# A change to a kernel

A Trainium2 kernel in raw Bass. Each change is traced through the code before it is run; then its result is given, and at the end why.

## The inputs

From the reference program:

~~~python
kernel_name = 'mk_gnn_ffn_d4_gnn_r16_f70b1a'
~~~

The reference program's inputs, by name, type and shape:

~~~text
x: float32 [3125, 256]
src: int32 [103125]
dst: int32 [103125]
edge_attr_64: float32 [103125, 64]
edge_type_8: int32 [103125]
edge_weight: float32 [103125]
node_type_4: int32 [3125]
L0_gnn_w: float32 [256, 256]
L0_gnn_b: float32 [256]
L0_ffn_sW1: float32 [256, 256]
L0_ffn_sb1: float32 [256]
L0_ffn_sW2: float32 [256, 128]
L0_ffn_sb2: float32 [128]
L0_ffn_sW3: float32 [128, 256]
L0_ffn_sb3: float32 [256]
L0_ffn_eW1: float32 [4, 256, 128]
L0_ffn_eb1: float32 [4, 128]
L0_ffn_eW2: float32 [4, 128, 64]
L0_ffn_eb2: float32 [4, 64]
L0_ffn_eW3: float32 [4, 64, 256]
L0_ffn_eb3: float32 [4, 256]
L0_ffn_gW: float32 [256, 4]
L0_ffn_gb: float32 [4]
L1_gnn_k_linears: float32 [4, 256, 256]
L1_gnn_q_linears: float32 [4, 256, 256]
L1_gnn_v_linears: float32 [4, 256, 256]
L1_gnn_a_linears: float32 [4, 256, 256]
L1_gnn_relation_att: float32 [8, 4, 64, 64]
L1_gnn_relation_msg: float32 [8, 4, 64, 64]
L1_gnn_relation_pri: float32 [8, 4]
L1_gnn_skip: float32 [4]
L1_ffn_gamma: float32 [256]
L1_ffn_beta: float32 [256]
L1_ffn_Wr: float32 [256, 8]
L1_ffn_br: float32 [8]
L1_ffn_W1: float32 [8, 256, 512]
L1_ffn_b1: float32 [8, 512]
L1_ffn_W2: float32 [8, 512, 256]
L1_ffn_b2: float32 [8, 256]
L2_gnn_Wq: float32 [256, 256]
L2_gnn_Wk: float32 [256, 256]
L2_gnn_Wv: float32 [256, 256]
L2_gnn_W1: float32 [64, 256]
L2_gnn_b1: float32 [256]
L2_gnn_W2: float32 [256, 8]
L2_gnn_b2: float32 [8]
L2_gnn_Wo: float32 [256, 256]
L2_gnn_bo: float32 [256]
L2_ffn_Wr: float32 [256, 8]
L2_ffn_br: float32 [8]
L2_ffn_ln_g: float32 [8, 256]
L2_ffn_ln_b: float32 [8, 256]
L2_ffn_W1: float32 [8, 256, 1024]
L2_ffn_b1: float32 [8, 1024]
L2_ffn_W2: float32 [8, 1024, 256]
L2_ffn_b2: float32 [8, 256]
L3_gnn_W: float32 [256, 256]
L3_gnn_a_src: float32 [256]
L3_gnn_a_dst: float32 [256]
L3_gnn_bias: float32 [256]
L3_ffn_Wr: float32 [256, 8]
L3_ffn_br: float32 [8]
L3_ffn_W1: float32 [8, 256, 256]
L3_ffn_b1: float32 [8, 256]
L3_ffn_g1: float32 [8, 256]
L3_ffn_be1: float32 [8, 256]
L3_ffn_m1: float32 [8, 256]
L3_ffn_v1: float32 [8, 256]
L3_ffn_W2: float32 [8, 256, 256]
L3_ffn_b2: float32 [8, 256]
L3_ffn_g2: float32 [8, 256]
L3_ffn_be2: float32 [8, 256]
L3_ffn_m2: float32 [8, 256]
L3_ffn_v2: float32 [8, 256]
L3_ffn_Wo: float32 [8, 256, 256]
L3_ffn_bo: float32 [8, 256]
~~~

## The kernel

This version passes the check below. Parts that the changes do not touch are left out, as marked.

~~~python
from contextlib import ExitStack
import numpy as np
import concourse.bass as bass
from concourse import mybir
F32 = mybir.dt.float32
BF16 = mybir.dt.bfloat16
I32 = mybir.dt.int32
ACT = mybir.ActivationFunctionType
ALU = mybir.AluOpType
AX = mybir.AxisListType
P = 128
NODES, EDGES, D = 3125, 103125, 256
KK = D // P
TILES = -(-NODES // P)
NPAD = TILES * P
# ... lines 16 to 18 left out
BATCH = 13
BATCHES = CHUNKS // BATCH
PAIRS = [(j, min(2, BATCH - j)) for j in range(0, BATCH, 2)]
UNROLL = 5
GROUP = UNROLL * P
HALF = GROUP // 2
BLOCK = 2 * P
# ... lines 26 to 28 left out
RUN = 2
SLOT_BATCH, SLOT_UNIT = 16, 8
SLOTS = 864
SLOT_BATCHES = SLOTS // SLOT_BATCH
# ... lines 33 to 36 left out
GATHERED = P + 1
RECORDS = 1 + EPAD + P
EDGE_ROWS = -(-CHUNKS // P)
class Kernel:
    def __init__(self, nc, a):
# ... lines 42 to 50 stand in the diff
        return Phase(self)
class Phase:
    def __init__(self, k):
# ... lines 54 to 64 left out
    def sb(self, name, shape, dt=F32):
        return self.stack.enter_context(self.nc.sbuf_tensor(self._name(name), shape, dt))
    def ps(self, name, shape, dt=F32):
        return self.stack.enter_context(self.nc.psum_tensor(self._name(name), shape, dt))
    def sem(self, name):
        s = self.nc.alloc_semaphore(self._name(name))
        self.sems.append(s)
        return s
class Chain:
    def __init__(self, eng, sem):
        self.eng, self.sem, self.n, self.base = eng, sem, 0, 0
    def __call__(self, ins):
        self.n += 1
        ins.then_inc(self.sem, 1)
        self.eng.wait_ge(self.sem, self.base + self.n)
def hot_by(eng, k, out, values, width):
    shape = [P, BATCH, width]
    return eng.tensor_tensor(out, k.lane_iota[:, 0:width].unsqueeze(1).to_broadcast(shape),
                             values.unsqueeze(2).to_broadcast(shape), ALU.is_equal)
def setup(k):
# ... lines 85 to 88 left out
    k.lane_iota = nc.alloc_sbuf_tensor("lane_iota", [P, P], F32)
    k.lane_col = nc.alloc_sbuf_tensor("lane_col", [P, 1], F32)
    places = SLOT_ROWS * P
    k.slot_rel = nc.dram_tensor("slot_rel", [1, places * P], BF16, kind="Internal").ap()
    k.slot_pens = [nc.dram_tensor(f"slot_pen_{n}", [1, places * P], F32, kind="Internal").ap()
                   for n in ("same", "first", "last")]
    k.batch_links = nc.dram_tensor("batch_links", [places // SLOT_BATCH, LINKS], F32, kind="Internal").ap()
    k.slot_starts = nc.dram_tensor("slot_starts", [1, places], I32, kind="Internal").ap()
    k.slot_src, k.slot_typed = (nc.dram_tensor(n, [P, SLOTS], I32, kind="Internal").ap() for n in ("slot_src", "slot_typed"))
# ... lines 98 to 106 left out
def edge_records(k, records):
    nc, a = k.nc, k.a
    R = EDGE_ROWS
    spans = [(r, r * P, min(P, CHUNKS - r * P)) for r in range(R)]
    with k.phase() as ph:
# ... lines 112 to 115 left out
        turned = [ph.ps(f"turned{r}", [P, 512]) for r in range(R)]
        type_in, loaded, made, typed = (ph.sem(n) for n in ("type_in", "loaded", "made", "typed"))
        full, filled, stored, padded = (ph.sem(n) for n in ("full", "filled", "stored", "padded"))
        with nc.Block() as block:
            @block.sync
            def _(sp):
# ... lines 122 to 127 left out
                sp.dma_start(records[0:1, :], outer[0:1, :]).then_inc(stored, 16)
                sp.dma_start(records[1 + EPAD:1 + EPAD + P, :], outer[:, :]).then_inc(stored, 16)
                sp.wait_ge(filled, 1)
                for r, c, m in spans:
                    rows = records[1 + c * P:1 + (c + m) * P, :].rearrange("(c e) f -> c (e f)", e=P)
                    sp.dma_start(rows, fields[0:m, r, :, :].rearrange("p e f -> p (e f)")).then_inc(stored, 16)
                sp.wait_ge(stored, 16 * (2 + R))
            @block.gpsimd
            def _(pool):
                pool.memset(outer[:, :], 0).then_inc(padded, 1)
                pool.wait_ge(padded, 1)
                pool.memset(outer[:, 1:2], NO_NODE).then_inc(padded, 1)
                pool.memset(fields[:, :, :, :], 0).then_inc(made, 1)
# ... lines 141 to 153 left out
            def _(pe):
                pe.wait_ge(typed, 1)
                for r, c, m in spans:
                    pe.transpose(turned[r][0:m, 0:P], etype_f[:, c:c + m], k.ident[:, :]).then_inc(full, 1)
def align_edges(k):
    nc, a = k.nc, k.a
    Q, T = SLOT_ROWS, TILES
# ... lines 161 to 166 left out
    with k.phase() as ph:
# ... lines 168 to 177 left out
        nodes = ph.sb("nodes", [P, Q, GATHERED])
# ... lines 179 to 185 left out
        turned = [ph.ps(f"turned{q}", [P, 512]) for q in range(4)]
        consts, counted, summed, chained = (ph.sem(n) for n in ("consts", "counted", "summed", "chained"))
# ... lines 188 to 190 left out
        with nc.Block() as block:
# ... lines 192 to 203 left out
            def _(dve):
# ... lines 205 to 266 left out
                B = SLOT_BATCH
# ... lines 268 to 321 left out
def clear_rows(eng, tables, zeros, cleared):
    per_dma, n = zeros.shape[1] // D, 0
    for table in tables:
        for at in range(0, table.shape[0], P * per_dma):
            rows = min(per_dma, (table.shape[0] - at) // P)
            eng.dma_start(table[at:at + P * rows, :].rearrange("(p r) d -> p (r d)", p=P), zeros[:, 0:rows * D]
                          ).then_inc(cleared, 16)
            n += 1
            eng.wait_ge(cleared, 16 * n)
# ... lines 331 to 338 left out
        self.res = ph.sb("edge_res", [P, 2, JOB])
# ... lines 340 to 344 left out
        self.stored = [ph.sem(f"edge_stored{u}") for u in range(2)]
# ... lines 346 to 358 left out
    def load(self, sp, b, u):
        for h in range(2):
            edges = bass.ds(b * (JOBS * JOB) + h * (2 * JOB), 2 * JOB)
            sp.dma_start(self.attr[h * 64:(h + 1) * 64, u, :], self.k.a["attr"][:, edges]).then_inc(self.attr_in[u], 16)
    def store(self, sp, b, u):
        sp.wait_ge(self.r_out, b + 2)
        for q in range(JOBS):
            edges = bass.ds(b * (JOBS * JOB) + q * JOB, JOB)
            sp.dma_start(self.k.edge_bias[:, edges], self.res[q * QUAD:q * QUAD + 8, u, :]).then_inc(self.stored[u], 16)
# ... lines 368 to 407 left out
        hot_lane = ph.sb("hot_lane", [P, 2, BATCH, P], BF16)
# ... lines 409 to 416 left out
        zeros, zeroed, cleared = ph.sb("zeros", [P, 8 * D]), ph.sem("zeroed"), ph.sem("cleared")
# ... lines 418 to 542 left out
        counted, aggregated, rooted, done = (ph.sem(n) for n in ("counted", "aggregated", "rooted", "done"))
# ... lines 544 to 549 left out
                def _(sp):
                    sp.dma_start(gb[:, 0, :], gamma.to_broadcast([P, D])).then_inc(loaded, 16)
                    sp.dma_start(gb[:, 1, :], beta.to_broadcast([P, D])).then_inc(loaded, 16)
# ... lines 553 to 578 left out
            def _(act):
                act.wait_ge(rooted, 1)
                act.activation(std[:, :], std[:, :], ACT.Sqrt).then_inc(rooted, 1)
                act.wait_ge(rooted, 4)
                for t in range(split_at, TILES):
                    act.activation(out[:, t, :], src[:, t, :], ACT.Identity, bias=shift[:, t:t + 1],
                                   scale=std[:, t:t + 1]).then_inc(done, 1)
def node_tiles(k, ph, src, width, load, rhs, evacuate, store=None, stores=0, xT=None, links=0,
               stage_width=None):
    nc = k.nc
    ring = ph.sb("tile_ring", [P, UNROLL, D])
# ... lines 590 to 592 left out
    turned = [ph.ps(f"turned{i}", [P, 512]) for i in range(8 - 3 * banks)]
# ... lines 594 to 597 left out
    stored = [ph.sem(f"stored{u}") for u in range(UNROLL)]
# ... lines 599 to 628 left out
            def _(pool):
                with pool.Fori(0, bodies) as i:
                    for u in range(UNROLL):
                        t = i * UNROLL + u
                        pool.wait_ge(ringT_full, t + 1)
                        pool.tensor_copy(xT[:, :, bass.ds(t * P, P)], ringT[:, u, :, :]).then_inc(kept, 1)
# ... lines 635 to 672 left out
SUM_COPIES = 5
# ... lines 674 to 682 left out
        lane = ph.sb("lane", [P, 1])
        before = ph.sb("before", [P, 2, BATCH])
        junk = ph.sb("junk", [P, BATCH, P])
        target = ph.sb("target", [P, 2, BATCH], I32)
# ... lines 687 to 693 left out
        consts = ph.sem("consts")
# ... lines 695 to 816 left out
        xn = ph.sb("xn", [P, TILES, D])
        normalize(k, k.x, xn)
        w = ph.sb("gcn_w", [P, KK, D])
        def load(sp, sem):
            sp.dma_start(w[:, :, :], a["L0_gnn_w"]).then_inc(sem, 16)
            return 16
        def evacuate(dve, t, product, stage, step):
            return dve.tensor_scalar(stage, product[:, 0, 0:D], k.dinv[:, bass.ds(t, 1)], None, ALU.mult)
        def store(sp, t, stage, sem):
            sp.dma_start(table[bass.ds(t * P, P), :], stage).then_inc(sem, 16)
# ... lines 827 to 830 left out
        parts = ph.sb("parts", [P, SUM_COPIES, TILES, D])
        bias = ph.sb("gcn_bias", [P, D])
        loaded, chained = ph.sem("loaded"), ph.sem("chained")
        GROUPS = TILES // UNROLL
# ... lines 835 to 837 left out
            def _(sp):
                sp.dma_start(bias[:, :], a["L0_gnn_b"].to_broadcast([P, D])).then_inc(loaded, 16)
                for g in range(GROUPS):
                    rows = slice(g * GROUP, (g + 1) * GROUP)
                    for m in range(SUM_COPIES):
                        sp.dma_start(parts[:, m, g * UNROLL:(g + 1) * UNROLL, :],
                                     copies[m][rows, :].rearrange("(t p) d -> p t d", p=P)).then_inc(parts_in[g], 16)
# ... lines 845 to 858 left out
def gate_weights(k, logits, gates, experts, kind, bias=None, chosen=None):
    nc = k.nc
    E = experts
    shape = [P, TILES, E]
# ... lines 863 to 869 left out
        loaded, consts, chained, exps, exp_in = (ph.sem(n) for n in ("loaded", "consts", "chained", "exps", "exp_in"))
# ... lines 871 to 873 left out
            def _(sp):
                sp.dma_start(br[:, :], bias.to_broadcast([P, E])).then_inc(loaded, 16)
            @block.gpsimd
            def _(pool):
                pool.memset(low[:, :, :], 1.0).then_inc(consts, 1)
                pool.wait_ge(consts, 1)
                pool.affine_select(out=low[:, :, :], in_=low[:, :, :], compare_op=ALU.is_gt, fill=0.0,
                                   base=0, pattern=[[1, E], [-1, E]], channel_multiplier=0).then_inc(consts, 1)
            @block.scalar
            def _(act):
                for n in range(n_exp):
                    act.wait_ge(exp_in, n + 1)
                    act.activation(work[:, :, :], work[:, :, :], ACT.Exp).then_inc(exps, 1)
# ... lines 887 to 945 left out
def mixture(k, xT, spec, weights, out_bias, act_func, bias, scale=None, gates=None):
# ... lines 947 to 949 left out
    SLOTS = 4 if J % 4 == 0 else 3
    slots = min(2, E)
    GROUPS = TILES // UNROLL
    with k.phase() as ph:
        w = ph.sb("expert_w", [P, slots, spec.columns])
        hidden = [ph.sb(f"hidden{l}", [P, -(-n // P), GROUP]) for l, n in enumerate(spec.dims[1:-1])]
        b_out = ph.sb("out_bias", [P, E, D])
# ... lines 957 to 959 left out
        units = [ph.ps(f"unit{i}", [P, 512]) for i in range(SLOTS)]
# ... lines 961 to 963 left out
        unit_full, unit_out, out_full, out_out, chained = (ph.sem(n) for n in (
# ... lines 965 to 975 left out
        with nc.Block() as block:
            @block.sync
            def _(sp):
                sp.dma_start(b_out[:, :, :], out_bias.rearrange("o (e d) -> o e d", e=E).to_broadcast([P, E, D])
                             ).then_inc(bias_in, 16)
                def load(e, s, pair):
                    sp.wait_ge(out_full, e * TILES)
                    sp.dma_start(w[:, s, :], weights[bass.ds(e, 1), :, :].rearrange("o p c -> (o p) c")
                                 ).then_inc(w_in[s], 16)
                experts(sp, load)
# ... lines 986 to 1009 left out
            def _(pe):
                pe.sem_inc(out_full, TILES)
                def expert(e, s, pair):
                    pe.wait_ge(w_in[s], pair * 16 + 16)
                    pe.sem_inc(started, 1)
                    def group(g, n):
                        for j in range(J):
# ... lines 1017 to 1020 left out
                            for kk in range(K):
                                rows = min(P, spec.dims[l] - kk * P)
# ... lines 1023 to 1032 left out
                        L = len(spec.dims) - 2
                        K = -(-spec.dims[L] // P)
                        for u in range(UNROLL):
                            pe.wait_ge(out_out, n * UNROLL + u)
                            for kk in range(K):
                                rows = min(P, spec.dims[L] - kk * P)
# ... lines 1039 to 1047 left out
            def _(dve):
                dve.sem_inc(out_out, 1)
                dve.wait_ge(bias_in, 16)
                def expert(e, s, pair):
                    def group(g, n):
                        for u in range(UNROLL):
# ... lines 1054 to 1056 left out
                            dve.wait_ge(out_out, n * UNROLL + (u + 1))
# ... lines 1058 to 1070 left out
                            ins.then_inc(out_out, 1)
                    groups(dve, e, group)
                experts(dve, expert)
class Dispatch:
    def __init__(self, k, ph, experts, hidden, affine):
        self.experts, self.hidden, self.affine = experts, hidden, affine
        self.blocks = (2 * NPAD + experts * (BLOCK - 1)) // BLOCK
        assert self.blocks % 2 == 0
        self.chunks = hidden // P
# ... lines 1080 to 1094 stand in the diff
        before_me, ones = ph.sb("before_me", [P, P]), ph.sb("ones", [P, P])
        block_no = ph.sb("block_no", [P, NB])
        rank, ends = ph.sb("rank", [P, E, TILES]), ph.sb("ends", [P, E, TILES + 1])
        blocks, block_end, first = (ph.sb(n, [P, E]) for n in ("blocks", "block_end", "first"))
        blocks_i = ph.sb("blocks_i", [P, E], I32)
# ... lines 1100 to 1129 stand in the diff
                    step(dve.tensor_tensor_scan(ends[:, e, 1:TILES + 1], ones[:, 0:TILES], tiles_ps[:, :, e], 0.0,
                                                ALU.mult, ALU.add))
                step(dve.tensor_tensor(rank[:, :, :], ends[:, :, 0:TILES], lanes_ps[:, :, :].rearrange("p t e -> p e t"),
                                       ALU.add))
                step(dve.tensor_scalar(blocks[:, :], ends[:, :, TILES], float(BLOCK - 1), None, ALU.add))
# ... lines 1135 to 1139 left out
                step(dve.scalar_tensor_tensor(rank[:, :, :], first[:, :].unsqueeze(2).to_broadcast([P, E, TILES]),
                                              float(BLOCK), rank[:, :, :], ALU.mult, ALU.add))
                took = chosen[:, :, :].rearrange("p t e -> p e t")
                step(dve.tensor_scalar(work[:, :, :], took, -1.0, -float(2 ** 20), ALU.add, ALU.mult))
                step(dve.tensor_tensor(work[:, :, :], work[:, :, :], rank[:, :, :], ALU.add))
# ... lines 1145 to 1151 stand in the diff
                    step(dve.tensor_tensor(work[:, :, :], work[:, :, :], gates[:, :, :].rearrange("p t e -> p e t"), ALU.mult))
                    step(dve.tensor_reduce(d.gates[:, n, :], work[:, :, :].rearrange(by_tile), AX.X, ALU.add))
                step(dve.tensor_tensor(passed[:, :, :], block_no[:, :].unsqueeze(2).to_broadcast([P, NB, E]),
                                       block_end[:, :].unsqueeze(1).to_broadcast([P, NB, E]), ALU.is_ge))
# ... lines 1156 to 1162 stand in the diff
    with k.phase() as ph:
        w1, w2 = ph.sb("first_part", [P, 2, d.columns]), ph.sb("second_part", [P, E, C * D])
        b2 = ph.sb("out_bias", [P, E, D])
        rows = ph.sb("rows", [P, 2, 2, D])
        xT = ph.sb("xT", [P, KK, BLOCK])
        hid = ph.sb("hidden", [P, C, BLOCK])
        res = ph.sb("results", [P, 2, 2, D])
        t_ps = ph.ps("turned", [P, KK, BLOCK])
        units = [ph.ps(f"unit{n}", [P, 512]) for n in range(UNITS)]
        outs = [ph.ps(f"out{h}", [P, 512]) for h in range(2)]
        w1_in = [ph.sem(f"first_part_in{u}") for u in range(2)]
        rows_in = [ph.sem(f"rows_in{u}") for u in range(2)]
# ... lines 1175 to 1181 stand in the diff
        def blocks(eng, body):
            with eng.Fori(0, NB // 2 - 1) as i:
                for u in range(2):
                    body(i * 2 + u, u, i, True)
            for u in range(2):
                body(NB - 2 + u, u, NB // 2 - 1, u == 0)
        with nc.Block() as block:
            @block.sync
            def _(sp):
# ... lines 1191 to 1198 stand in the diff
                sp.dma_start(b2[:, :, :], out_bias.rearrange("o (e d) -> o e d", e=E).to_broadcast([P, E, D])
# ... lines 1200 to 1228 stand in the diff
                                               k.ident[:, :])
                    ins.then_inc(turned, 1)
                def compute(s, u, turn, more):
                    pe.wait_ge(xT_full, s + 1)
                    pe.wait_ge(w1_in[u], turn * 16 + 16)
# ... lines 1234 to 1244 left out
                    for h in range(2):
                        pe.wait_ge(out_out, s * 2 + (h + 1))
# ... lines 1247 to 1253 left out
            def _(act):
                act.sem_inc(unit_out, UNITS - 1)
                def hidden(s, u, turn, more):
                    act.wait_ge(out_full, s * 2 + 4)
                    for c in range(C):
                        act.wait_ge(unit_full, s * C + (c + 1))
                        act.activation(hid[:, c, :], units[c % UNITS][:, 0:BLOCK], ACT.Gelu,
                                       bias=w1[:, u, d.bias_at + c:d.bias_at + c + 1]).then_inc(unit_out, 1)
                blocks(act, hidden)
            @block.vector
            def _(dve):
                reg = dve.alloc_register(ph._name("expert"))
                dve.sem_inc(out_out, 2)
                dve.wait_ge(w2_in, 16 * (1 + E))
                def keep_rows(s, u, turn):
                    dve.wait_ge(turned, s + 1)
# ... lines 1270 to 1272 left out
                    dve.wait_ge(w1_in[u], turn * 16 + 16)
                    for kk in range(KK):
                        at = d.affine_at + 2 * kk
                        ins = dve.tensor_scalar(xT[:, kk, :], t_ps[:, kk, :], w1[:, u, at:at + 1], w1[:, u, at + 1:at + 2],
                                                ALU.mult, ALU.add)
                    ins.then_inc(xT_full, 1)
# ... lines 1279 to 1285 stand in the diff
                        dve.tensor_tensor(res[:, u, h, :], outs[h][:, 0:D], b2[:, bass.ds(e, 1), :].rearrange("p o d -> p (o d)"),
                                          ALU.add).then_inc(out_out, 1)
                keep_rows(0, 0, 0)
                blocks(dve, results)
def combine_visits(k, d):
    GROUPS = TILES // UNROLL
    with k.phase() as ph:
        got = ph.sb("got", [P, 2, TILES, D])
# ... lines 1294 to 1311 stand in the diff
                        for t in range(g * UNROLL, (g + 1) * UNROLL):
                            xt = k.x[:, t, :]
                            dve.scalar_tensor_tensor(xt, got[:, n, t, :], d.gates[:, n, t:t + 1], xt, ALU.mult, ALU.add
                                                     ).then_inc(added, 1)
# ... lines 1316 to 1323 stand in the diff
        wr = ph.sb("router", [P, KK, experts])
        def load(sp, sem):
            sp.dma_start(wr[:, :, :], router).then_inc(sem, 16)
            return 16
        def evacuate(dve, t, product, stage, step):
            return dve.tensor_copy(logits[:, bass.ds(t, 1), :], product[:, 0, 0:experts])
        node_tiles(k, ph, xn, experts, load, wr, evacuate, xT=xT)
# ... lines 1331 to 1335 left out
            def _(sp):
                for dst, src in pairs:
                    sp.dma_start(dst, src).then_inc(loaded, 16)
                sp.wait_ge(loaded, 16 * len(pairs))
def attention_pass(k, table, qs, heads, sums, bias=None):
    nc = k.nc
    H, B, HD, NB, U = heads, SLOT_BATCH, D // heads, SLOT_BATCHES, SLOT_UNIT
    W, R, E = H * (HD + 1), B * H, U * P
    GROUPS, HALF_U = B // RUN, U // 2
# ... lines 1345 to 1349 left out
    with k.phase() as ph:
        staged = ph.sb("index_staged", [P, 2, B], I32)
        rows = ph.sb("rows", [P, 4, U, 2 * D])
# ... lines 1353 to 1372 left out
        rows_in = [[ph.sem(f"rows_in{n}_{h}") for h in range(2)] for n in range(4)]
# ... lines 1374 to 1384 left out
        cleared, turning, loading = ph.sem("cleared"), ph.sem("turning"), ph.sem("loading")
# ... lines 1386 to 1402 left out
        with nc.Block() as block:
            @block.sync
            def _(sp):
# ... lines 1406 to 1419 left out
                def load_pens(t):
# ... lines 1421 to 1423 left out
                    for pen, pens in zip((same, in_first, in_last), k.slot_pens):
                        per_head = pens[:, bass.ds(b * (2 * E), 2 * E)].rearrange("o (j e) -> (o j) e", j=B)
                        sp.dma_start(pen[0:R, 0:P], per_head.unsqueeze(1).to_broadcast([B, H, P])).then_inc(pens_in, 16)
# ... lines 1427 to 1430 left out
                def load(t, first, left):
                    after, second = later(t, 1), later(t, 2)
                    if left > 1:
                        load_rel(second, 0)
                        load_rel(second, 1)
                    if left:
                        load_pens(after)
                    if left > 1 and bias is not None:
                        load_bias(second)
# ... lines 1440 to 1450 left out
            def _(pool):
                def gather(t, first, left):
# ... lines 1453 to 1652 left out
            def _(dve):
# ... lines 1654 to 1761 left out
                def batch(t, first, left):
                    before, after, second = later(t, -1), later(t, 1), later(t, 2)
# ... lines 1764 to 1824 left out
                dve.wait_ge(added, NB * GROUPS + 2)
def normalized_sums(k, sums, heads, out):
    HD = D // heads
# ... lines 1828 to 1831 left out
            def _(dve):
                step = Chain(dve, chained)
                step(dve.tensor_scalar(share[:, :, :], sums[:, :, :, HD], 0.5, None, ALU.max))
                step(dve.reciprocal(share[:, :, :], share[:, :, :]))
                for t in range(TILES):
                    ins = dve.tensor_tensor(out[:, t, :].rearrange("p (h d) -> p h d", h=heads), sums[:, t, :, 0:HD],
                                            share[:, t, :].unsqueeze(2).to_broadcast([P, heads, HD]), ALU.mult)
                step(ins)
def typed_tables(k, xn, kinds, qs, table):
    nc, a = k.nc, k.a
    HD = D // L1_HEADS
    R4 = RELS // 2
    PAIR = 2 * P
    TURNS = (TILES + 1) // 2
    with k.phase() as ph:
# ... lines 1847 to 1853 stand in the diff
        kvT = ph.sb("kvT", [P, 2, KK, PAIR])
        stage = ph.sb("stage", [P, 2, RELS, 2, D])
        rest = ph.sb("rest", [P, 2, D])
        m_ps = [ph.ps(f"masked{kk}", [P, TYPES, P]) for kk in range(KK)]
        kv_ps, q_ps = ph.ps("kv", [P, 2, KK, PAIR]), ph.ps("q", [P, 2, D])
        r_ps = [ph.ps(f"related{i}", [P, R4, P]) for i in range(3)]
        loaded, zeroed, blocked = ph.sem("loaded"), ph.sem("zeroed"), ph.sem("blocked")
# ... lines 1861 to 1863 left out
        stored, chained = [ph.sem(f"stored{h}") for h in range(2)], ph.sem("chained")
# ... lines 1865 to 1871 left out
        with nc.Block() as block:
            @block.sync
            def _(sp):
                sp.dma_start(weights[:, :, :, :, :], a["L1_gnn_w"]).then_inc(loaded, 16)
                sp.dma_start(pri[:, :, :], a["L1_gnn_pri"]).then_inc(loaded, 16)
                sp.wait_ge(zeroed, 1)
                for n, name in enumerate(("L1_gnn_att", "L1_gnn_msg")):
                    for h in range(2):
                        at = slice(h * HD, (h + 1) * HD)
                        for o in range(KK):
                            sp.dma_start(blocks[at, n, o, :, at], a[name][at, o, :, :]).then_inc(blocked, 16)
                def store(t, more):
                    for h in range(2):
                        for n in range(2):
                            sp.wait_ge(outs[n], t * J + (h + 1) * (J // 2))
                        sp.dma_start(table.rearrange("(n r) d -> n (r d)", r=RELS)[bass.ds(t * PAIR + h * P, P), :],
                                     stage[:, h, :, :, :].rearrange("p r n d -> p (r n d)")).then_inc(stored[h], 16)
                pairs(sp, store)
                for h in range(2):
                    sp.wait_ge(stored[h], 16 * TURNS)
            @block.gpsimd
# ... lines 1893 to 1901 stand in the diff
                    act.activation(ring[:, :, :], xn[:, bass.ds(t * 2, 2), :], ACT.Copy).then_inc(ring_full, 1)
                def empty(t):
# ... lines 1904 to 1907 left out
                def pair(t, more):
# ... lines 1909 to 1917 left out
                    for j in range(0, 2 * J, 2):
                        h, _, o, rels = job(j)
                        if j % J == 0:
                            act.wait_ge(stored[h], t * 16)
# ... lines 1922 to 1924 left out
                act.wait_ge(zeroed, 2)
# ... lines 1926 to 1929 left out
            def _(dve):
# ... lines 1931 to 1937 left out
                def mask(t):
                    shape = [P, 2 * TYPES, P]
# ... lines 1940 to 1943 left out
                def pair(t, more):
# ... lines 1945 to 1951 left out
                    for j in range(1, 2 * J, 2):
                        h, _, o, rels = job(j)
                        if j % J == 1:
                            dve.wait_ge(stored[h], t * 16)
# ... lines 1956 to 2003 left out
def layer1_gnn(k):
    nc, a = k.nc, k.a
    H, HD = L1_HEADS, D // L1_HEADS
    table = nc.dram_tensor("l1_kv", [RELS * (TILES + 1) * P, 2 * D], F32, kind="Internal").ap()
    with k.phase() as ph:
# ... lines 2009 to 2016 left out
                def _(sp):
                    sp.dma_start(types[:, :], a["type_lanes"]).then_inc(loaded, 16)
                    sp.dma_start(skip[:, :], a["L1_gnn_skip"].to_broadcast([P, TYPES])).then_inc(loaded, 16)
                @block.scalar
                def _(act):
                    act.wait_ge(loaded, 32)
                    act.activation(skip[:, :], skip[:, :], ACT.Sigmoid).then_inc(squashed, 1)
# ... lines 2024 to 2036 left out
        with k.phase() as inner:
            xn = inner.sb("xn", [P, TILES + 1, D])
# ... lines 2039 to 2044 left out
        def load(sp, sem):
            for y in range(TYPES):
                sp.dma_start(wa[:, :, y * D:(y + 1) * D], a["L1_gnn_wa"][:, y, :, :]).then_inc(sem, 16)
            return 16 * TYPES
# ... lines 2049 to 2058 left out
def layer2_gnn(k):
    nc, a = k.nc, k.a
    H = 8
    HD = D // H
    table = nc.dram_tensor("l2_kv", [NPAD, 2 * D], F32, kind="Internal").ap()
# ... lines 2064 to 2069 left out
                xn = middle.sb("xn", [P, TILES, D])
                normalize(k, k.x, xn)
                w, rest = middle.sb("kvq_w", [P, KK, 3 * D]), middle.sb("rest", [P, D])
                def load(sp, sem):
                    sp.dma_start(w[:, :, :], a["L2_gnn_kvq"]).then_inc(sem, 16)
                    sp.dma_start(k.slot_index[:, :], k.slot_src).then_inc(sem, 16)
                    sp.dma_start(k.slot_start[0:1, :], k.slot_starts[:, 0:SLOTS]).then_inc(sem, 16)
                    return 48
# ... lines 2078 to 2087 left out
                def store(sp, t, stage, sem):
                    sp.dma_start(table[bass.ds(t * P, P), :], stage[:, 0:2 * D]).then_inc(sem, 16)
# ... lines 2090 to 2095 left out
        def load(sp, sem):
            sp.dma_start(wo[:, :, :], a["L2_gnn_Wo"]).then_inc(sem, 16)
            sp.dma_start(bo[:, :], a["L2_gnn_bo"].to_broadcast([P, D])).then_inc(sem, 16)
            return 32
# ... lines 2100 to 2105 left out
NODE_COLS = 5
def gat_pass(k, table, dst_scores, sums):
    nc = k.nc
    B, NB, U = SLOT_BATCH, SLOT_BATCHES, SLOT_UNIT
    ROW, W, E = D + 2, D + 3, U * P
    GROUPS, HALF_U = B // RUN, U // 2
# ... lines 2112 to 2114 left out
        nodes, rest = ph.sb("nodes", [P, TILES, NODE_COLS], BF16), ph.sb("rest", [P, TILES])
        staged = ph.sb("index_staged", [P, 2, B], I32)
        rows = ph.sb("rows", [P, 4, U, ROW])
# ... lines 2118 to 2136 left out
        rows_in = [[ph.sem(f"rows_in{n}_{h}") for h in range(2)] for n in range(4)]
# ... lines 2138 to 2147 left out
        cleared, splits, turning, loading = ph.sem("cleared"), ph.sem("splits"), ph.sem("turning"), ph.sem("loading")
# ... lines 2149 to 2183 left out
                def load(t, first, left):
                    if left > 1:
                        load_rel(later(t, 2), 0)
                        load_rel(later(t, 2), 1)
                    if left:
                        load_pens(later(t, 1))
# ... lines 2190 to 2515 left out
            xn, numbers = middle.sb("xn", [P, TILES, D]), middle.sb("numbers", [P, TILES])
# ... lines 2517 to 2521 left out
                numbered = inner.sem("numbered")
                with nc.Block() as block:
                    @block.gpsimd
                    def _(pool):
                        pool.iota(numbers[:, :], [[P, TILES]], base=0, channel_multiplier=1,
                                  allow_small_or_imprecise_dtypes=True).then_inc(numbered, 1)
                        pool.wait_ge(numbered, 1)
                    @block.tensor
                    def _(pe):
                        for kk in range(KK):
                            for o in range(KK):
                                ins = pe.matmul(ps[:, 2 * kk:2 * kk + 2], wo[:, o, kk * P:(kk + 1) * P], att[:, o, :],
                                                start=o == 0, stop=o == KK - 1)
                        ins.then_inc(folded, 1)
                    @block.vector
                    def _(dve):
                        dve.wait_ge(folded, 1)
                        for kk in range(KK):
                            dve.tensor_copy(wt[:, kk, D:D + 2], ps[:, 2 * kk:2 * kk + 2])
                        dve.tensor_tensor(k.x[:, :, :], k.x[:, :, :], xn[:, :, :], ALU.add).then_inc(copied, 1)
                        dve.wait_ge(copied, 1)
            def load(sp, sem):
                return 0
# ... lines 2545 to 2549 left out
            def store(sp, t, stage, sem):
                sp.dma_start(htab[bass.ds(t * P, P), :], stage).then_inc(sem, 16)
# ... lines 2552 to 2560 left out
                def _(sp):
                    sp.dma_start(bias[:, :], a["L3_gnn_bias"].to_broadcast([P, D])).then_inc(loaded, 16)
# ... lines 2563 to 2585 left out
        xT, gates, logits = ph.sb("xT", [P, KK, NPAD]), ph.sb("gates", [P, TILES, 4]), ph.sb("logits", [P, TILES, 4])
        with k.phase() as inner:
            xn = inner.sb("xn", [P, TILES, D])
# ... lines 2589 to 2598 left out
        xn, gates, chosen, logits = (ph.sb("xn", [P, TILES, D]), ph.sb("gates", [P, TILES, E]),
                                     ph.sb("chosen", [P, TILES, E]), ph.sb("logits", [P, TILES, E]))
        normalize(k, k.x, xn)
        normalize(k, xn, xn, gamma=a["L1_ffn_gamma"], beta=a["L1_ffn_beta"])
# ... lines 2603 to 2608 left out
        xn, gates, chosen, logits = (ph.sb("xn", [P, TILES, D]), ph.sb("gates", [P, TILES, E]),
                                     ph.sb("chosen", [P, TILES, E]), ph.sb("logits", [P, TILES, E]))
# ... lines 2611 to 2619 left out
        xT, gates, logits = ph.sb("xT", [P, KK, NPAD]), ph.sb("gates", [P, TILES, E]), ph.sb("logits", [P, TILES, E])
        with k.phase() as inner:
            xn = inner.sb("xn", [P, TILES, D])
# ... lines 2623 to 2641 left out
                def _(act):
                    act.wait_ge(rooted, 1)
                    act.activation(v[:, :, :], v[:, :, :], ACT.Sqrt).then_inc(rooted, 1)
# ... lines 2645 to 2655 left out
        stored = ph.sem("stored")
        with nc.Block() as block:
            @block.sync
            def _(sp):
                full = NODES // P
                sp.dma_start(out[0:full * P, :].rearrange("(t p) d -> p t d", p=P), k.x[:, 0:full, :]
                             ).then_inc(stored, 16)
                sp.dma_start(out[full * P:NODES, :], k.x[0:NODES - full * P, full, :]).then_inc(stored, 16)
                sp.wait_ge(stored, 32)
def lay_out(i):
    o = {}
    def padded(a, rows, fill=0):
# ... lines 2668 to 2693 left out
        return np.ascontiguousarray(np.concatenate(cols, axis=2))
# ... lines 2695 to 2702 left out
        return np.ascontiguousarray(np.concatenate(cols, axis=2))
# ... lines 2704 to 2736 left out
        parts = [packed(w), columns(b).transpose(1, 0, 2)]
# ... lines 2738 to 2740 left out
        return np.ascontiguousarray(np.concatenate(parts, axis=2))
# ... lines 2742 to 2763 left out
~~~

## The check

Each version is built for the chip and then run in the instruction-level simulator with its race detector on. The run must end, and the outputs must be finite and agree with the reference within bounds. A version can fail by a data race, a semaphore race, a deadlock, NaN or inf, wrong values, a read of memory that it has not written, or a refusal by the build. The simulator fills memory that was never written with NaN and refuses most reads of bytes that still belong to an earlier tile.

## Change 1, to the kernel above

~~~diff
--- before.py
+++ after.py
@@ -42,9 +42,6 @@
         self.nc, self.a = nc, a
         self.uid = 0
         self.gcn_rows = nc.dram_tensor("gcn_rows", [NWIN, D], F32, kind="Internal").ap()
-        self.routed_layers = 0
-        self.slot_rows = [nc.dram_tensor(f"slot_rows{n}", [(2 * NPAD + 8 * (BLOCK - 1)) // BLOCK * BLOCK, D], F32,
-                                         kind="Internal").ap() for n in range(2)]
         self.gcn_sums = [nc.dram_tensor(f"gcn_sums{m}", [NWIN, D], F32, kind="Internal").ap() for m in range(SUM_COPIES)]
         self.edge_bias = nc.dram_tensor("edge_bias", [8, EPAD + P], F32, kind="Internal").ap()
     def phase(self):
@@ -1080,15 +1077,14 @@
         self.bias_at = KK * hidden
         self.affine_at = self.bias_at + self.chunks
         self.columns = self.affine_at + (2 * KK if affine else 0)
+        self.units = self.blocks * 2
         k.uid += 1
-        self.rows = k.slot_rows[k.routed_layers]
-        k.routed_layers += 1
-        assert self.rows.shape[0] == self.blocks * BLOCK
-        self.results = k.nc.dram_tensor(f"slot_results_{k.uid}", [self.blocks * BLOCK, D], F32, kind="Internal").ap()
-        self.slots = ph.sb("slots", [P, 2, TILES], I32)
+        self.nodes = k.nc.dram_tensor(f"routed_nodes_{k.uid}", [NPAD, D], F32, kind="Internal").ap()
+        self.visits = k.nc.dram_tensor(f"visits_{k.uid}", [2 * NPAD + P, D], F32, kind="Internal").ap()
+        self.source, self.target = (ph.sb(n, [P, self.units], I32) for n in ("slot_source", "slot_target"))
         self.gates = ph.sb("slot_gates", [P, 2, TILES])
         self.block_expert = ph.sb("block_expert", [P, self.blocks], I32)
-def assign_slots(k, d, chosen, gates):
+def assign_slots(k, d, xn, chosen, gates):
     nc = k.nc
     E, NB = d.experts, d.blocks
     with k.phase() as ph:
@@ -1100,30 +1096,51 @@
         work, slot = ph.sb("work", [P, E, TILES]), ph.sb("slot", [P, 2, TILES])
         passed = ph.sb("passed", [P, NB, E])
         number = ph.sb("number", [P, NB])
+        V, NU, HALVES = 2 * TILES, d.units, 32.0
+        slot_i, unit_i = ph.sb("slot_i", [P, V], I32), ph.sb("unit_i", [P, V], I32)
+        unit, lane, visit = (ph.sb(n, [P, V]) for n in ("unit", "lane", "visit"))
+        hot_lane, by_unit = ph.sb("hot_lane", [P, V, P], BF16), ph.sb("by_unit", [P, V, 2, NU], BF16)
+        second, empty, node = (ph.sb(n, [P, NU]) for n in ("second", "empty", "node"))
         lanes_ps, tiles_ps = (ph.ps(n, [P, TILES, E]) for n in ("lanes_before", "tile_totals"))
+        inverse_ps = ph.ps("inverse", [P, 512])
         consts, counted, chained = ph.sem("consts"), ph.sem("counted"), ph.sem("chained")
+        by_unit_full, hot_lane_full, inverse_full = (ph.sem(n) for n in ("by_unit_full", "hot_lane_full", "inverse_full"))
+        nodes_stored = ph.sem("nodes_stored")
         with nc.Block() as block:
+            @block.sync
+            def _(sp):
+                sp.dma_start(d.nodes.rearrange("(t p) d -> p t d", p=P), xn[:, :, :]).then_inc(nodes_stored, 16)
+                sp.wait_ge(nodes_stored, 16)
             @block.gpsimd
             def _(pool):
                 pool.memset(ones[:, :], 1.0).then_inc(consts, 1)
                 pool.memset(before_me[:, :], 1.0).then_inc(consts, 1)
                 pool.iota(block_no[:, :], [[1, NB]], base=0, channel_multiplier=0,
                           allow_small_or_imprecise_dtypes=True).then_inc(consts, 1)
-                pool.wait_ge(consts, 3)
+                pool.iota(visit[:, :].rearrange("p (n t) -> p n t", n=2), [[int(HALVES), 2], [1, TILES]], base=1,
+                          channel_multiplier=0, allow_small_or_imprecise_dtypes=True).then_inc(consts, 1)
+                pool.wait_ge(consts, 4)
                 pool.affine_select(out=before_me[:, :], in_=before_me[:, :], compare_op=ALU.is_gt, fill=0.0,
                                    base=0, pattern=[[1, P]], channel_multiplier=-1).then_inc(consts, 1)
             @block.tensor
             def _(pe):
-                pe.wait_ge(consts, 4)
+                pe.wait_ge(consts, 5)
                 flat = chosen[:, :, :].rearrange("p t e -> p (t e)")
                 pe.matmul(lanes_ps[:, :, :].rearrange("p t e -> p (t e)"), before_me[:, :], flat, start=True, stop=True)
                 pe.matmul(tiles_ps[:, :, :].rearrange("p t e -> p (t e)"), ones[:, :], flat, start=True, stop=True
                           ).then_inc(counted, 1)
+                pe.wait_ge(by_unit_full, 2)
+                for n in range(2):
+                    pe.wait_ge(hot_lane_full, n + 1)
+                    for v in range(n * TILES, (n + 1) * TILES):
+                        ins = pe.matmul(inverse_ps[:, 0:2 * NU], hot_lane[:, v, :],
+                                        by_unit[:, v, :, :].rearrange("p c u -> p (c u)"), start=v == 0, stop=v == V - 1)
+                ins.then_inc(inverse_full, 1)
             @block.vector
             def _(dve):
                 step = Chain(dve, chained)
                 by_tile = "p e t -> p t e"
-                dve.wait_ge(consts, 4)
+                dve.wait_ge(consts, 5)
                 step(dve.memset(ends[:, :, :], 0.0))
                 dve.wait_ge(counted, 1)
                 for e in range(E):
@@ -1145,7 +1162,24 @@
                 step(dve.tensor_reduce(slot[:, 0, :], work[:, :, :].rearrange(by_tile), AX.X, ALU.min))
                 step(dve.tensor_tensor(work[:, :, :], rank[:, :, :], took, ALU.mult))
                 step(dve.tensor_reduce(slot[:, 1, :], work[:, :, :].rearrange(by_tile), AX.X, ALU.max))
-                step(dve.tensor_copy(d.slots[:, :, :], slot[:, :, :]))
+                flat_slot = slot[:, :, :].rearrange("p n t -> p (n t)")
+                step(dve.tensor_copy(slot_i[:, :], flat_slot))
+                step(dve.tensor_scalar(unit_i[:, :], slot_i[:, :], 7, None, ALU.logical_shift_right))
+                step(dve.tensor_copy(unit[:, :], unit_i[:, :]))
+                step(dve.scalar_tensor_tensor(lane[:, :], unit[:, :], -float(P), flat_slot, ALU.mult, ALU.add))
+                units_shape = [P, V, NU]
+                step(dve.tensor_tensor(by_unit[:, :, 0, :], k.lane_iota[:, 0:NU].unsqueeze(1).to_broadcast(units_shape),
+                                       unit[:, :].unsqueeze(2).to_broadcast(units_shape), ALU.is_equal))
+                step(dve.tensor_tensor(by_unit[:, :, 1, :], by_unit[:, :, 0, :],
+                                       visit[:, :].unsqueeze(2).to_broadcast(units_shape), ALU.mult))
+                step(dve.tensor_scalar(by_unit[:, :, 0, :], by_unit[:, :, 0, :], k.lane_col[:, 0:1], None, ALU.mult))
+                dve.sem_inc(by_unit_full, 2)
+                lanes_shape = [P, TILES, P]
+                for n in range(2):
+                    of = slice(n * TILES, (n + 1) * TILES)
+                    dve.tensor_tensor(hot_lane[:, of, :], k.lane_iota[:, :].unsqueeze(1).to_broadcast(lanes_shape),
+                                      lane[:, of].unsqueeze(2).to_broadcast(lanes_shape), ALU.is_equal
+                                      ).then_inc(hot_lane_full, 1)
                 for n in range(2):
                     step(dve.tensor_tensor(work[:, :, :], rank[:, :, :],
                                            slot[:, n, :].unsqueeze(1).to_broadcast([P, E, TILES]), ALU.is_equal))
@@ -1156,7 +1190,17 @@
                 step(dve.tensor_reduce(number[:, :], passed[:, :, :], AX.X, ALU.add))
                 step(dve.tensor_scalar(number[:, :], number[:, :], float(E - 1), None, ALU.min))
                 step(dve.tensor_copy(d.block_expert[:, :], number[:, :]))
-def expert_blocks(k, d, xn, first_part, second_part, out_bias):
+                dve.wait_ge(inverse_full, 1)
+                lane_of, visit_of = inverse_ps[:, 0:NU], inverse_ps[:, NU:2 * NU]
+                step(dve.tensor_scalar(second[:, :], visit_of, HALVES, None, ALU.is_gt))
+                step(dve.tensor_scalar(empty[:, :], visit_of, 0.5, None, ALU.is_lt))
+                step(dve.scalar_tensor_tensor(node[:, :], second[:, :], -HALVES, visit_of, ALU.mult, ALU.add))
+                step(dve.tensor_scalar(node[:, :], node[:, :], -1.0, float(P), ALU.add, ALU.mult))
+                step(dve.tensor_tensor(node[:, :], node[:, :], lane_of, ALU.add))
+                step(dve.tensor_scalar(d.source[:, :], node[:, :], 0.0, None, ALU.max))
+                step(dve.scalar_tensor_tensor(node[:, :], second[:, :], float(NPAD), node[:, :], ALU.mult, ALU.add))
+                step(dve.scalar_tensor_tensor(d.target[:, :], empty[:, :], float(2 * NPAD + P), node[:, :], ALU.mult, ALU.add))
+def expert_blocks(k, d, first_part, second_part, out_bias):
     nc = k.nc
     E, C, H, NB = d.experts, d.chunks, d.hidden, d.blocks
     UNITS = 4
@@ -1175,7 +1219,6 @@
         stored = [ph.sem(f"stored{u}") for u in range(2)]
         w2_in, turned, xT_full = ph.sem("second_part_in"), ph.sem("turned"), ph.sem("xT_full")
         unit_full, unit_out, out_full, out_out = (ph.sem(n) for n in ("unit_full", "unit_out", "out_full", "out_out"))
-        storing, moved = ph.sem("storing"), ph.sem("rows_moved")
         def expert_of(eng, reg, s):
             eng.reg_load(reg, d.block_expert[0:1, bass.ds(s, 1)])
             return nc.snap(reg, min_val=0, max_val=E - 1)
@@ -1191,8 +1234,6 @@
                 reg = sp.alloc_register(ph._name("expert"))
                 def load(s, u, turn, more):
                     sp.wait_ge(out_full, s * 2 + 2)
-                    sp.dma_start(rows[:, u, :, :], d.rows[bass.ds(s * BLOCK, BLOCK), :].rearrange("(h p) d -> p h d", p=P)
-                                 ).then_inc(rows_in[u], 16)
                     e = expert_of(sp, reg, s)
                     sp.dma_start(w1[:, u, :], first_part[bass.ds(e, 1), :, :].rearrange("o p c -> (o p) c")
                                  ).then_inc(w1_in[u], 16)
@@ -1200,29 +1241,37 @@
                              ).then_inc(w2_in, 16)
                 for e in range(E):
                     sp.dma_start(w2[:, e, :], second_part[e, :, :]).then_inc(w2_in, 16)
-                sp.wait_ge(moved, 16 * 2 * TILES)
                 blocks(sp, load)
             @block.gpsimd
             def _(pool):
-                for t in range(TILES):
-                    for n in range(2):
+                def gather(s):
+                    if s > 1:
+                        pool.wait_ge(turned, s - 1)
+                    for h in range(2):
                         pool.indirect_dma_start(
-                            out=d.rows, out_offset=bass.IndirectOffsetOnAxis(ap=d.slots[:, n, t:t + 1], axis=0),
-                            in_=xn[:, t, :], in_offset=None).then_inc(moved, 16)
-                def store(s, u, turn, more):
-                    pool.wait_ge(out_out, s * 2 + 4)
-                    pool.sem_inc(storing, 1)
-                    pool.dma_start(d.results[bass.ds(s * BLOCK, BLOCK), :].rearrange("(h p) d -> p h d", p=P),
-                                   res[:, u, :, :]).then_inc(stored[u], 16)
-                blocks(pool, store)
+                            out=rows[:, s % 2, h, :], out_offset=None, in_=d.nodes,
+                            in_offset=bass.IndirectOffsetOnAxis(ap=d.source[:, s * 2 + h:s * 2 + h + 1], axis=0)
+                        ).then_inc(rows_in[s % 2], 16)
+                def scatter(s):
+                    for h in range(2):
+                        pool.wait_ge(out_out, s * 2 + (h + 3))
+                        pool.indirect_dma_start(
+                            out=d.visits, out_offset=bass.IndirectOffsetOnAxis(ap=d.target[:, s * 2 + h:s * 2 + h + 1], axis=0),
+                            in_=res[:, s % 2, h, :], in_offset=None).then_inc(stored[s % 2], 16)
+                for s in range(2):
+                    gather(s)
+                for s in range(NB):
+                    if s + 2 < NB:
+                        gather(s + 2)
+                    scatter(s)
                 for u in range(2):
-                    pool.wait_ge(stored[u], 16 * (NB // 2))
+                    pool.wait_ge(stored[u], 32 * (NB // 2))
             @block.tensor
             def _(pe):
                 reg = pe.alloc_register(ph._name("expert"))
                 pe.sem_inc(out_full, 4)
                 def turn_rows(s, u, turn):
-                    pe.wait_ge(rows_in[u], turn * 16 + 16)
+                    pe.wait_ge(rows_in[u], turn * 32 + 32)
                     for kk in range(KK):
                         for h in range(2):
                             ins = pe.transpose(t_ps[:, kk, h * P:(h + 1) * P], rows[:, u, h, kk * P:(kk + 1) * P],
@@ -1279,7 +1328,7 @@
                 def results(s, u, turn, more):
                     if more:
                         keep_rows(s + 1, 1 - u, turn + u)
-                    dve.wait_ge(stored[u], turn * 16)
+                    dve.wait_ge(stored[u], turn * 32)
                     e = expert_of(dve, reg, s)
                     for h in range(2):
                         dve.wait_ge(out_full, s * 2 + (h + 5))
@@ -1294,18 +1343,21 @@
         got_in = [ph.sem(f"got_in{g}") for g in range(GROUPS)]
         added = ph.sem("added")
         with k.nc.Block() as block:
-            @block.gpsimd
-            def _(pool):
-                for t in range(TILES):
-                    for n in range(2):
-                        pool.indirect_dma_start(
-                            out=got[:, n, t, :], out_offset=None, in_=d.results,
-                            in_offset=bass.IndirectOffsetOnAxis(ap=d.slots[:, n, t:t + 1], axis=0)
-                        ).then_inc(got_in[t // UNROLL], 16)
+            def load(eng, n):
+                for g in range(GROUPS):
+                    rows = d.visits[n * NPAD + g * GROUP:n * NPAD + (g + 1) * GROUP, :]
+                    eng.dma_start(got[:, n, g * UNROLL:(g + 1) * UNROLL, :], rows.rearrange("(t p) d -> p t d", p=P)
+                                  ).then_inc(got_in[g], 16)
+            @block.sync
+            def _(sp):
+                load(sp, 0)
+            @block.scalar
+            def _(act):
+                load(act, 1)
             @block.vector
             def _(dve):
                 for g in range(GROUPS):
-                    dve.wait_ge(got_in[g], 16 * 2 * UNROLL)
+                    dve.wait_ge(got_in[g], 16 * 2)
                     for n in range(2):
                         if n == 1:
                             dve.wait_ge(added, (2 * g + 1) * UNROLL)
@@ -1316,8 +1368,8 @@
 def sparse_mixture(k, xn, chosen, gates, experts, hidden, parts, out_bias, affine):
     with k.phase() as ph:
         d = Dispatch(k, ph, experts, hidden, affine)
-        assign_slots(k, d, chosen, gates)
-        expert_blocks(k, d, xn, parts[0], parts[1], out_bias)
+        assign_slots(k, d, xn, chosen, gates)
+        expert_blocks(k, d, parts[0], parts[1], out_bias)
         combine_visits(k, d)
 def routed(k, xn, xT, router, experts, logits):
     with k.phase() as ph:
@@ -1847,7 +1899,6 @@
         weights = ph.sb("typed_w", [P, 3, TYPES, KK, D])
         blocks = ph.sb("relation_blocks", [P, 2, KK, RELS, P])
         pri = ph.sb("pri", [P, KK, RELS])
-        zeros, cleared = ph.sb("zeros", [P, 2 * D]), ph.sem("cleared")
         ring = ph.sb("tile_ring", [P, 2, D])
         diag = ph.sb("diag", [P, 2, TYPES, P])
         masked = ph.sb("masked", [P, KK, TYPES, PAIR])
@@ -1893,9 +1944,7 @@
             def _(pool):
                 pool.memset(blocks[:, :, :, :, :], 0.0).then_inc(zeroed, 1)
                 pool.memset(xn[:, TILES, :], 0.0).then_inc(zeroed, 1)
-                pool.memset(zeros[:, :], 0.0).then_inc(zeroed, 1)
-                pool.wait_ge(zeroed, 3)
-                clear_rows(pool, k.slot_rows, zeros, cleared)
+                pool.wait_ge(zeroed, 2)
             @block.scalar
             def _(act):
                 def fetch(t):
~~~

### Trace

1. Hunks in order.
- `Kernel.__init__`: `slot_rows` and `routed_layers` go.
- `Dispatch`: `rows`, `results`, `slots` become DRAM `nodes` [3200,256] and `visits` [6528,256], plus SBUF `source`, `target` [P,units] I32.
- `assign_slots`: new SBUF tiles, one PSUM tile `inverse_ps`, four semaphores, an SP block, one more `consts` increment, 50 matmuls, and DVE steps before and after them.
- `expert_blocks`: SP's row load goes. Pool gathers `rows` and scatters `res`; `rows_in` and `stored` count 32 per block; `storing` and `moved` go.
- `combine_visits`: plain loads on SP and ACT; `got_in` target is 32.
- `typed_tables`: `zeros`, `cleared` and `clear_rows` go; `zeroed` ends at 2.

2. Sizes. TILES = 25 and NPAD = 3200. The removed assert ties blocks to 8 experts: (6400 + 8*255)//256 = 32, so NB = 32, `units` = 64, V = 50. `hot_lane` is 50*128*2 = 12800 bytes per partition and `by_unit` 50*2*64*2 = 12800. The phase's whole SBUF total cannot be formed from the printed lines.

3. `consts`. Two memsets and two iotas give 4, `pool.wait_ge(consts, 4)` needs all four, and the affine select makes 5. PE and DVE wait for 5. No subset can satisfy either wait. `visit` is n*32 + t + 1: 1..25 and 33..57.

4. Slot arithmetic. `slot_i` is an exact copy of an fp32 integer below 8192; shifting by 7 gives unit 0..63; `lane` = slot - 128*unit. Values put into bf16 are 0/1, partition numbers up to 127 and visits up to 57, each within 8 significant bits, so exact. `by_unit[:, :, 1, :]` is made from the 0/1 form before `by_unit[:, :, 0, :]` is scaled by `lane_col`; the chain wait between them protects that order. The writer of `lane_col` is in left-out setup lines; its allocation is printed and permanent.

5. Does PE read those operands early? `dve.sem_inc(by_unit_full, 2)` is a sequencer operation, which alone would not prove completion, but each preceding `step` waits on `chained`. The hot-lane increments are attached to their own tensor_tensor instructions. PE waits 1 before v = 0..24 and 2 before v = 25..49. The first visit has `start=True` and the last `stop=True`; no other group opens in between. Slots are unique, so each output cell receives at most one nonzero product.

6. PSUM. `inverse_ps` is a full [P,512] tile and its matmul writes 128 fp32 columns, 512 bytes. `lanes_ps` and `tiles_ps` are 800 bytes each. Could packing put `inverse_ps` across a bank line, at byte 1600? The printed lines do not show the allocator's placement, so that remains uncertainty and not a finding. DVE reads of the inverse wait for `inverse_full`, attached to the last matmul; the Trainium skill says matmuls complete in program order. Each DVE instruction there has just one PSUM tensor input.

7. Decode. Tile 0, choice 0, lane 5: visit 1, second 0, node (1-1)*128+5 = 5, source 5, target 5. Tile 24, choice 1, lane 127: visit 57, second 1, node (25-1)*128+127 = 3199, source 3199, target 6399. Empty cell: visit 0, lane 0, node -128, source max(-128,0) = 0, target 6528-128 = 6400. `visits` has 6528 rows, so every index lies inside. `is_gt` 32 keeps 25 and 33 apart.

8. `d.nodes`. SP writes all 25 tiles and waits 16 in that block, before the later phase gathers. Its source `xn` is not written there. Empty slots gather node 0, which is finite.

9. Gather reuse. Gathers 0 and 1 fill both buffers. In loop s = 0, gather(2) waits `turned` >= 1, when the transposes of block 0 have finished reading buffer 0. For s = 15, gather(17) waits 16, hence block 15. The last, gather(31), is issued at s = 29 and waits 30. `turn_rows` waits `turn * 32 + 32`, the full sum of both halves; the next gather into that buffer cannot add before PE has passed and turned it.

10. Can the Pool loop lock up? Scatter(0) waits for `out_out` 3 and 4, after block 0. DVE's `results(0)` first needs `turned` 2 for block 1, but gather(1) was issued before the loop. At a middle s, gather(s+1) was issued in trip s-1 ahead of scatter(s-1), and gather(s+2) needs only block s turned. At s = 30 and 31 no gather is issued. The PE call sequence is partly left out, but no printed wait makes a cycle.

11. Results. DVE starts `out_out` at 2 and adds one for each half: half h of block s gives 2s+h+3, exactly the scatter's wait. DVE reuses `res[:, u]` after `stored[u]` reaches `turn * 32`: turn 1 needs both scatters of block u, turn 15 needs 480. Pool finally waits 32*16 = 512. Removed `storing` has only an increment among printed lines.

12. Do two scatters write the same DRAM row? Real visits have unique targets, but each empty cell names 6400. There are 8192-6400 = 1792 empty cells, so duplicates within one DMA and between neighbouring DMAs occur. Block s is ordered behind s-2 through `stored` and `out_out`, but halves, and blocks s and s-1, are not. The Trainium skill, on DMA, says two DMAs through one engine are unordered and that a repeated scatter index keeps one writer's row. Thus the bytes of row 6400 are undetermined. Does anything consume them? `combine_visits` takes `n * NPAD + g * GROUP` up to row 6399, so no. Values are safe; whether the detector resolves indirect targets to actual rows is the open risk.

13. `combine_visits`. For each g, SP and ACT each add 16, and DVE waits 32. Five groups per choice cover 3200 rows. All were scattered and awaited in the preceding phase, since every choice has one slot, padding included.

14. `typed_tables`. Pool now gives `zeroed` 2; SP waits 1 and ACT waits 2, so no wait needs the deleted third increment. No printed reader of `slot_rows` remains. Left-out lines cannot be judged.

15. Weighing. Counts, buffer reuse and index decoding hold. The riskiest access is the unordered discarded writes at row 6400; values are closed by `rows = d.visits[n * NPAD + g * GROUP:n * NPAD + (g + 1) * GROUP, :]`, which never reads that row. A race report there ranks first among possible failures, PSUM placement second. The forecast is a pass, with moderate confidence.

Verdict before the run: it passes the check (chance of passing: 68 in 100).

### Result

The version failed with a data race.

~~~text
RaceCondition: Single-core race (core 0)
WRITE(visits_539) without proper synchronization with prior op WRITE(visits_539) that updates stored0_595 to 48, but this WRITE only waited on stored0_595 >= 32 since its last clear or decrement (11114 increments before that are not counted). Both are SDMA packets (numbered per (queue, engine) ring, over the whole run, in the order their producers registered them): prior is packets on SWDGE queue 0 (qPoolDynamic) engines 14,15 (#1714 on engine 0); current is packets on SWDGE queue 0 (qPoolDynamic) engines 0,1,2,3,4,5,6,7,8,9,10,11,12,13,14,15 (#1715 on engine 0): the two DMAs spray these bytes [cut]
Prior Instruction I-11309 :  PL DMACopy out=[dt.float32@visits_539_set:[[256, 6528], [1, 256]]] in=[dt.float32@results_583_set:[[1024, 128], [1, 256]], dt.int32@slot_target_541_set+4:[[64, 128], [1, 1]], R[Pool_last_index_11307]] queue=qPoolDynamic mode=Copy oob_is_err=True cce_op=AluOpType.bypass single_packet=False ant_dge_precooked=False  update:S[stored0_595]+=16
Current Instruction I-11313 :  PL DMACopy out=[dt.float32@visits_539_set:[[256, 6528], [1, 256]]] in=[dt.float32@results_583_set+256:[[1024, 128], [1, 256]], dt.int32@slot_target_541_set+5:[[64, 128], [1, 1]], R[Pool_last_index_11311]] queue=qPoolDynamic mode=Copy oob_is_err=True cce_op=AluOpType.bypass single_packet=False ant_dge_precooked=False  update:S[stored0_595]+=16
~~~

## Trying a fix

Step 12 found it: I-11309 and I-11313 scatter `slot_target` columns 4 and 5, block 2's halves, both updating `stored0`; empty cells in both name row 6400 of `visits_539`. Every empty slot needs its own row, 6400 + 128*unit + lane, which also removes duplicates inside one DMA.

~~~diff
--- before.py
+++ after.py
@@ -1081,5 +1081,5 @@
         k.uid += 1
         self.nodes = k.nc.dram_tensor(f"routed_nodes_{k.uid}", [NPAD, D], F32, kind="Internal").ap()
-        self.visits = k.nc.dram_tensor(f"visits_{k.uid}", [2 * NPAD + P, D], F32, kind="Internal").ap()
+        self.visits = k.nc.dram_tensor(f"visits_{k.uid}", [2 * NPAD + self.units * P, D], F32, kind="Internal").ap()
         self.source, self.target = (ph.sb(n, [P, self.units], I32) for n in ("slot_source", "slot_target"))
         self.gates = ph.sb("slot_gates", [P, 2, TILES])
@@ -1200,5 +1200,7 @@
                 step(dve.tensor_scalar(d.source[:, :], node[:, :], 0.0, None, ALU.max))
                 step(dve.scalar_tensor_tensor(node[:, :], second[:, :], float(NPAD), node[:, :], ALU.mult, ALU.add))
-                step(dve.scalar_tensor_tensor(d.target[:, :], empty[:, :], float(2 * NPAD + P), node[:, :], ALU.mult, ALU.add))
+                step(dve.tensor_scalar(second[:, :], k.lane_iota[:, 0:NU], float(P), float(2 * NPAD + P), ALU.mult, ALU.add))
+                step(dve.scalar_tensor_tensor(second[:, :], second[:, :], k.lane_col[:, 0:1], empty[:, :], ALU.add, ALU.mult))
+                step(dve.tensor_tensor(d.target[:, :], second[:, :], node[:, :], ALU.add))
 def expert_blocks(k, d, first_part, second_part, out_bias):
     nc = k.nc
~~~

Empty cells now target 6400 + 128*u + p, at most 14591 of 14592 rows, exact in fp32; real targets keep their value because `empty` is 0 there. All 8192 targets differ, so no two scatters share bytes. `second` is overwritten only after its last use, behind a chain wait, and no SBUF is added. The larger DRAM tensor and faults in later phases that never ran are the remaining risks, so a pass is likely. Chance of passing: 86 in 100.

The patched version passed the check.

The pass confirms that distinct rows remove the reported race; the patched version was not run on a chip. The patch cures the overlap and adds no order between scatters. It costs a larger `visits`, 14592 rows instead of 6528, and two more chained DVE steps. "Every empty slot needs its own row" is too strong: one row per lane, with a completion wait between scatters, would also keep the writes apart.

## Why change 1 failed

Two writes to the same bytes with no order between them are a race under the check, whether or not the row is read. The Trainium skill on DMA agrees that sharing an engine or queue does not order them.

On a chip the result would be unharmed: the skill says a repeated row keeps one writer's data, and `combine_visits` stops at row 6399. Only the checker objects.

The earlier kernel scattered only real visits to unique slots and stored results in disjoint blocks.

The trace in hindsight. Step 12 reached the cause, then closed with "Values are safe" and left the detector as "the open risk". Step 15 kept it as a risk and forecast a pass.

The doubt it left open was whether the detector resolves indirect targets to rows. It does: the patched version leaves the scatters and their waits as they are, changes only where empty cells go, and passes. That the row is never read bears on the values alone; the stated check fails a version for a data race by itself and has no clause about later reads. The index arithmetic in step 7 already fixed the address, so a half with padding followed by an all-padding half collides whenever one expert leaves more than 128 cells empty.

Step 12's ordering of block s behind s-2 is right and matches the reported wait at 32. The counts for `got_in` (32) and `stored` (512) hold. Step 6's doubt about PSUM placement did not come true: the patched version keeps those tiles and passes. No second fault showed.

To carry over. When a change pads an indirect scatter with a shared dummy row, compute the padded index and check whether two unordered DMAs can both write it. Under this race detector that fails even if the row is never read, so keep the writes apart: give each padded cell its own row, as the patched version does, or give each lane its own row and put a completion wait between the DMAs. A completion wait with a single shared row would still leave that row repeated within one DMA.
